# Expert pipeline of the routed MoE: separate progress semaphores per stage, new order of the TensorE stages, third hidden buffer

A Trainium2 kernel in raw Bass, reviewed for correctness before it was run.

## The reference

~~~python
import numpy as np
import jax
import jax.numpy as jnp
def _softmax(x, axis=-1):
    return jax.nn.softmax(x, axis=axis)
def _gelu(x):
    return jax.nn.gelu(x, approximate=True)
def _silu(x):
    return jax.nn.silu(x)
def _sigmoid(x):
    return jax.nn.sigmoid(x)
def _layernorm(x, axis=-1, eps=1e-05):
    m = jnp.mean(x, axis=axis, keepdims=True)
    v = jnp.var(x, axis=axis, keepdims=True)
    return (x - m) / jnp.sqrt(v + eps)
def _scatter_add(tgt, idx, src, axis=0):
    return tgt.at[idx].add(src)
def _segment_sum(src, seg, n):
    return jax.ops.segment_sum(src, seg, n)
kernel_name = 'mk_flamingo_gated_d1_seqx_r4_0a0707'
def setup_inputs(seed: int=0):
    np.random.seed(seed)
    _w = jnp.asarray
    def _rec_inputs():
        import jax
        import jax.numpy as jnp
        _rk = jax.random.key(seed)
        x = 7.22e-05 + 1 * jax.random.normal(jax.random.fold_in(_rk, 1), (4, 1024, 256), jnp.float32)
        _lenS = 1024 - jax.random.randint(jax.random.fold_in(_rk, 7), (4,), 0, max(1, 1024 // 4) + 1, jnp.int32)
        _lenS2 = 154 - jax.random.randint(jax.random.fold_in(_rk, 8), (4,), 0, max(1, 154 // 4) + 1, jnp.int32)
        _ctx_768P = jax.random.normal(jax.random.fold_in(_rk, 11), (4, 16, 192), jnp.float32)
        _ctx_768c = jax.random.dirichlet(jax.random.fold_in(_rk, 511), 0.3 * jnp.ones((16,), jnp.float32), (4, 154))
        _ctx_768t = jnp.einsum('bsk,bkd->bsd', _ctx_768c, _ctx_768P)
        _ctx_768t = _ctx_768t * jax.lax.rsqrt(jnp.mean(jnp.square(_ctx_768t)) + 1e-12) * 0.953939
        ctx_768 = -0.000191848 + 0.999787 * (_ctx_768t + 0.3 * jax.random.normal(jax.random.fold_in(_rk, 611), (4, 154, 192), jnp.float32))
        _validS = jnp.arange(1024)[None, :] < _lenS[:, None]
        _validS2 = jnp.arange(154)[None, :] < _lenS2[:, None]
        _causal = jnp.tril(jnp.ones((1024, 1024), dtype=bool))
        mask_BxS2_bk0 = jnp.logical_not(jnp.broadcast_to(_validS2[:, :], (4, 154)))
        _g = jax.random.normal(jax.random.fold_in(_rk, 9001), (2, 1), jnp.float32)
        _g = jnp.sign(_g) * jnp.maximum(jnp.abs(_g), 1.0) + (_g == 0) * 1.0
        g_xattn = _g[0]
        g_ffn = _g[1]
        return (x, ctx_768, mask_BxS2_bk0, g_xattn, g_ffn)
    x, ctx_768, mask_BxS2_bk0, g_xattn, g_ffn = _rec_inputs()
    def _L0_xattn_setup():
        import jax, jax.numpy as jnp
        import numpy as np
        HEADS = 8
        DIM_HEAD = 64
        QUERY_DIM = 256
        CONTEXT_DIM = 192
        INNER = HEADS * DIM_HEAD
        key = jax.random.key(seed)
        ks = jax.random.split(key, 8)
        b, n, j = (4, 512, 512)
        x = jax.random.normal(ks[0], (b, n, QUERY_DIM), dtype=jnp.float32)
        context = jax.random.normal(ks[1], (b, j, CONTEXT_DIM), dtype=jnp.float32)
        mask = jax.random.randint(ks[2], (b, j), 0, 2).astype(jnp.bool_)
        W_q = jax.random.normal(ks[3], (QUERY_DIM, INNER), dtype=jnp.float32) / np.sqrt(QUERY_DIM)
        W_k = jax.random.normal(ks[4], (CONTEXT_DIM, INNER), dtype=jnp.float32) / np.sqrt(CONTEXT_DIM)
        W_v = jax.random.normal(ks[5], (CONTEXT_DIM, INNER), dtype=jnp.float32) / np.sqrt(CONTEXT_DIM)
        W_o = jax.random.normal(ks[6], (INNER, QUERY_DIM), dtype=jnp.float32) / np.sqrt(INNER)
        b_o = jax.random.normal(ks[7], (QUERY_DIM,), dtype=jnp.float32) * 0.01
        return {'x': x, 'context': context, 'mask': mask, 'W_q': W_q, 'W_k': W_k, 'W_v': W_v, 'W_o': W_o, 'b_o': b_o}
    _L0_xattn_all = _L0_xattn_setup()
    _L0_xattn_in = {k: v for k, v in _L0_xattn_all.items() if k in ('W_q', 'W_k', 'W_v', 'W_o', 'b_o')}
    del _L0_xattn_all
    def _L0_ffn_setup():
        import jax, jax.numpy as jnp
        import numpy as np
        HIDDEN = 256
        MOE_INTER = 128
        SHARED_INTER = 512
        N_EXPERTS = 32
        TOP_K = 6
        N_GROUP = 8
        TOPK_GROUP = 4
        ROUTED_SCALE = 2.5
        def _relu2(x):
            return jnp.square(jax.nn.relu(x))
        def _router(x, gate_w, e_bias):
            T = x.shape[0]
            logits = x.astype(jnp.float32) @ gate_w.astype(jnp.float32).T
            scores = jax.nn.sigmoid(logits)
            sc = scores + e_bias[None, :]
            g = sc.reshape(T, N_GROUP, N_EXPERTS // N_GROUP)
            group_scores = jax.lax.top_k(g, 2)[0].sum(-1)
            group_idx = jax.lax.top_k(group_scores, TOPK_GROUP)[1]
            group_mask = jnp.zeros_like(group_scores).at[jnp.arange(T)[:, None], group_idx].set(1.0)
            score_mask = jnp.repeat(group_mask, N_EXPERTS // N_GROUP, axis=1)
            masked = jnp.where(score_mask > 0, sc, 0.0)
            topk_idx = jax.lax.stop_gradient(jax.lax.top_k(masked, TOP_K)[1])
            topk_w = jnp.take_along_axis(scores, topk_idx, axis=1)
            topk_w = topk_w / (topk_w.sum(-1, keepdims=True) + 1e-20)
            topk_w = topk_w * ROUTED_SCALE
            return (topk_idx, topk_w)
        if __name__ == '__main__':
            out = reference(**setup_inputs())
            print(out.shape, out.dtype)
        key = jax.random.key(seed)
        ks = jax.random.split(key, 6)
        s = 0.02
        return {'hidden_states': jax.random.normal(ks[0], (2, 256, HIDDEN), jnp.float32), 'gate_w': jax.random.normal(ks[1], (N_EXPERTS, HIDDEN), jnp.float32) * s, 'e_bias': jnp.zeros((N_EXPERTS,), jnp.float32), 'up_w': jax.random.normal(ks[2], (N_EXPERTS, MOE_INTER, HIDDEN), jnp.float32) * s, 'down_w': jax.random.normal(ks[3], (N_EXPERTS, HIDDEN, MOE_INTER), jnp.float32) * s, 'shared_up_w': jax.random.normal(ks[4], (SHARED_INTER, HIDDEN), jnp.float32) * s, 'shared_down_w': jax.random.normal(ks[5], (HIDDEN, SHARED_INTER), jnp.float32) * s}
    _L0_ffn_all = _L0_ffn_setup()
    _L0_ffn_in = {k: v for k, v in _L0_ffn_all.items() if k in ('gate_w', 'e_bias', 'up_w', 'down_w', 'shared_up_w', 'shared_down_w')}
    del _L0_ffn_all
    return {'x': x, 'ctx_768': ctx_768, 'mask_BxS2_bk0': mask_BxS2_bk0, 'g_xattn': g_xattn, 'g_ffn': g_ffn, 'L0_xattn_W_q': _L0_xattn_in['W_q'], 'L0_xattn_W_k': _L0_xattn_in['W_k'], 'L0_xattn_W_v': _L0_xattn_in['W_v'], 'L0_xattn_W_o': _L0_xattn_in['W_o'], 'L0_xattn_b_o': _L0_xattn_in['b_o'], 'L0_ffn_gate_w': _L0_ffn_in['gate_w'], 'L0_ffn_e_bias': _L0_ffn_in['e_bias'], 'L0_ffn_up_w': _L0_ffn_in['up_w'], 'L0_ffn_down_w': _L0_ffn_in['down_w'], 'L0_ffn_shared_up_w': _L0_ffn_in['shared_up_w'], 'L0_ffn_shared_down_w': _L0_ffn_in['shared_down_w']}
def reference(x, ctx_768, mask_BxS2_bk0, g_xattn, g_ffn, L0_xattn_W_q, L0_xattn_W_k, L0_xattn_W_v, L0_xattn_W_o, L0_xattn_b_o, L0_ffn_gate_w, L0_ffn_e_bias, L0_ffn_up_w, L0_ffn_down_w, L0_ffn_shared_up_w, L0_ffn_shared_down_w):
    import jax
    import jax.numpy as jnp
    def _L0_xattn_ref(x, context, mask, W_q, W_k, W_v, W_o, b_o):
        import jax, jax.numpy as jnp
        import numpy as np
        HEADS = 8
        DIM_HEAD = 64
        QUERY_DIM = 256
        CONTEXT_DIM = 192
        INNER = HEADS * DIM_HEAD
        b, n, _ = x.shape
        j = context.shape[1]
        scale = DIM_HEAD ** (-0.5)
        q = (x @ W_q).reshape(b, n, HEADS, DIM_HEAD)
        k = (context @ W_k).reshape(b, j, HEADS, DIM_HEAD)
        v = (context @ W_v).reshape(b, j, HEADS, DIM_HEAD)
        sim = jnp.einsum('bihd,bjhd->bhij', q, k) * scale
        max_neg = -jnp.finfo(sim.dtype).max
        sim = jnp.where(mask[:, None, None, :], sim, max_neg)
        attn = jax.nn.softmax(sim, axis=-1)
        out = jnp.einsum('bhij,bjhd->bihd', attn, v).reshape(b, n, INNER)
        return out @ W_o + b_o
    def _L0_ffn_ref(hidden_states, gate_w, e_bias, up_w, down_w, shared_up_w, shared_down_w):
        import jax, jax.numpy as jnp
        import numpy as np
        HIDDEN = 256
        MOE_INTER = 128
        SHARED_INTER = 512
        N_EXPERTS = 32
        TOP_K = 6
        N_GROUP = 8
        TOPK_GROUP = 4
        ROUTED_SCALE = 2.5
        def _relu2(x):
            return jnp.square(jax.nn.relu(x))
        def _router(x, gate_w, e_bias):
            T = x.shape[0]
            logits = x.astype(jnp.float32) @ gate_w.astype(jnp.float32).T
            scores = jax.nn.sigmoid(logits)
            sc = scores + e_bias[None, :]
            g = sc.reshape(T, N_GROUP, N_EXPERTS // N_GROUP)
            group_scores = jax.lax.top_k(g, 2)[0].sum(-1)
            group_idx = jax.lax.top_k(group_scores, TOPK_GROUP)[1]
            group_mask = jnp.zeros_like(group_scores).at[jnp.arange(T)[:, None], group_idx].set(1.0)
            score_mask = jnp.repeat(group_mask, N_EXPERTS // N_GROUP, axis=1)
            masked = jnp.where(score_mask > 0, sc, 0.0)
            topk_idx = jax.lax.stop_gradient(jax.lax.top_k(masked, TOP_K)[1])
            topk_w = jnp.take_along_axis(scores, topk_idx, axis=1)
            topk_w = topk_w / (topk_w.sum(-1, keepdims=True) + 1e-20)
            topk_w = topk_w * ROUTED_SCALE
            return (topk_idx, topk_w)
        if __name__ == '__main__':
            out = reference(**setup_inputs())
            print(out.shape, out.dtype)
        B, S, H = hidden_states.shape
        x = hidden_states.reshape(-1, H)
        T = x.shape[0]
        topk_idx, topk_w = _router(x, gate_w, e_bias)
        combine = jnp.zeros((T, N_EXPERTS), topk_w.dtype).at[jnp.arange(T)[:, None], topk_idx].add(topk_w)
        h = _relu2(jnp.einsum('th,eih->tei', x, up_w))
        h = h * combine[:, :, None]
        moe_out = jnp.einsum('tei,ehi->th', h, down_w)
        shared = _relu2(x @ shared_up_w.T) @ shared_down_w.T
        return (moe_out + shared).reshape(B, S, H)
    x = x + jnp.tanh(g_xattn[0]) * _L0_xattn_ref(_layernorm(x, axis=-1), ctx_768, mask_BxS2_bk0, L0_xattn_W_q, L0_xattn_W_k, L0_xattn_W_v, L0_xattn_W_o, L0_xattn_b_o)
    x = x + jnp.tanh(g_ffn[0]) * _L0_ffn_ref(_layernorm(x, axis=-1), L0_ffn_gate_w, L0_ffn_e_bias, L0_ffn_up_w, L0_ffn_down_w, L0_ffn_shared_up_w, L0_ffn_shared_down_w)
    return x
_drawn_inputs = setup_inputs
def setup_inputs(seed=0):
    import zlib
    import numpy as np
    out = dict(_drawn_inputs(seed))
    spreads = {'L0_ffn_e_bias': (0.0, 0.374)}
    factors = {'L0_xattn_b_o': 8.0, 'L0_ffn_gate_w': 3.297, 'L0_ffn_up_w': 2.71}
    for name, (base, spread) in spreads.items():
        noise = np.random.default_rng([zlib.crc32(name.encode()), seed]).standard_normal(out[name].shape)
        drawn = base * np.exp(spread * noise) if base else spread * noise
        out[name] = jnp.asarray(drawn.astype(out[name].dtype))
    for name, factor in factors.items():
        out[name] = (out[name] * factor).astype(out[name].dtype)
    return out
~~~

## The kernel before

This version passed the check below.

Parts that the change does not touch are left out, as marked.

~~~python
from contextlib import ExitStack
import concourse.bass as bass
from concourse import mybir
F32 = mybir.dt.float32
BF16 = mybir.dt.bfloat16
I32 = mybir.dt.int32
U32 = mybir.dt.uint32
U8 = mybir.dt.uint8
ALU = mybir.AluOpType
ACT = mybir.ActivationFunctionType
AX_X = mybir.AxisListType.X
P = 128
EPS = 1e-5
BIG = 3.0e38
MASKED = 2.0 ** 100
RSQRT_MAGIC = 1597463007.0
ROUTED_SCALE = 2.5
N_TOK, D = 4096, 256
NB, J = 4, 154
NH, DH, INNER = 8, 64, 512
KC, MC = D // P, INNER // P
NE, NG, GE, TOPG, TOPK = 32, 8, 4, 4, 6
NT = N_TOK // P
TB = 4
NBLK = NT // TB
JP = 160
NCH = NH * JP // P
N_WIN = 8
BANK_H = (3, 2, 3)
BANK_0 = (0, 3, 5)
HALVES = ((0, 4), (1, 5), (2, 6), (3, 7))
REGION = N_TOK + P
N_TILES = 224
N_PAIRS = N_TILES // 2
DUMMY = NE * REGION
WIN = P + J + P
V_SIZE = N_WIN * P
V_AT = NT * D
K_AT = V_AT + NB * V_SIZE
PROB_AT = K_AT + MC * NB * J
Q_AT = PROB_AT + NCH * P
ATT_AT = Q_AT + MC * P
TAIL = NE * 512
RING_BANKS = (0, 1, 2, 3, 4, 5, 7)
FIRST_Q = 11
HEAD_ORDER = ((0, 0), (1, 1), (0, 1), (1, 2), (2, 2), (3, 3), (2, 3), (3, 4), (4, 5), (5, 6), (4, 6), (5, 7), (6, 7),
              (7, 8), (6, 8), (7, 9))
C_EYE, C_IOTA, C_BASE, C_TRI, C_CUM, C_TILE, C_EXP, C_SEG, C_PAD, C_DST = 0, 128, 160, 192, 320, 448, 672, 673, 674, 675
C_UP = C_DST + TB * TOPK
PAUSE = 320
WARM = 32
R_ID, R_W, R_TO, R_BASE, ROW = D, D + TOPK, D + 2 * TOPK, D + 3 * TOPK, D + 3 * TOPK + 2
GAP, FULL = 5, 3
DVE_NORM = tuple(t for t in range(10, NT) if t % 4 in (2, 3))
ACT_NORM = tuple(t for t in range(10, NT) if t % 4 in (0, 1))
ROW_0 = DUMMY - TOPK * N_TOK
EARLY, EARLY_PAIRS, XT_EARLY = 10, 14, 16
SEG_END = (EARLY, EARLY, 12, 16, 20, 24, 28, 30, 31, NT)
NSEG = len(SEG_END)
NTAB = -(-NSEG // 4)
C_ALL = C_UP + 4 * NTAB
TABLES = [(4 * a, min(4, NSEG - 4 * a) * NE) for a in range(NTAB)]
DONE = [-(-((TOPK * P * t + NE * (P - 1)) // P) // 2) for t in SEG_END[:-1]]
assert (TOPK * P * EARLY - NE * (P - 1)) // P >= 2 * EARLY_PAIRS
PART_READY = {0: DONE[1], EARLY: DONE[2], 12: DONE[3], 16: DONE[4], 20: DONE[5], 24: DONE[6]}
PART_LOAD = {DONE[1] + 5 + 11 * t // 5: t for t in range(24)}
PART_LOAD.update({DONE[6] + 5 + 2 * i: 24 + i for i in range(4)})
STORED = sum(p + 13 < N_PAIRS for p in PART_LOAD)
N_EARLY, N_LAST = len(PART_LOAD), NT - SEG_END[6]
ROWS_T, UP, DOWN = 1, 3, 5
LATE = [(i, s) for i in range(FULL, NBLK) for s in range(8) if i >= GAP or s >= 4][:-2 * TB]
SHARED_STEP = {1 + 27 * k // 7: task for k, task in enumerate(LATE)}
LAST = NBLK - 1
def flamingo_block(nc, x, x_t, ctx_t, mask, g_xattn, g_ffn, w_q, w_k, w_v, w_o, b_o, gate_t, e_bias,
                   w_sh, w_moe, consts, out):
    x_tiles = x.rearrange("(t p) d -> p t d", p=P)
    out_tiles = out.rearrange("(t p) d -> t p d", p=P)
    rows = nc.dram_tensor("routed_rows", [DUMMY + NE * P + P, ROW], F32, kind="Internal").ap()
    parts = nc.dram_tensor("token_parts", [TOPK * N_TOK + N_TILES * P, D], F32, kind="Internal").ap()
    part_tiles = parts[0:TOPK * N_TOK, :].rearrange("(t p k) d -> t p (k d)", p=P, k=TOPK)
    with ExitStack() as ctx:
        def sb(name, shape, dt):
            return ctx.enter_context(nc.sbuf_tensor(name, shape, dt))
        def sem(name):
            return ctx.enter_context(nc.semaphore(name))
        ps = ctx.enter_context(nc.psum_tensor("ps", [P, 8, 512], F32))
        x_all = sb("x_all", [P, NT, D], F32)
# ... lines 88 to 117 left out
        x_n1 = sb("x_n1", [P, 2, D], F32)
        x1t = sb("x1t", [P, KC, P], F32)
        mean_w = x1t[:, 1, :]
        q_t = [big[:, Q_AT:ATT_AT].rearrange("p (m n) -> p m n", m=MC),
               x_n1[:, :, :].rearrange("p a d -> p (a d)").rearrange("p (m n) -> p m n", m=MC)]
        x_n2 = sb("x_n2", [P, 8, ROW], F32)
        mid = sb("mid", [P, 12 * ROW + 2 * 1024], F32)
        ring = mid[:, 0:12 * ROW].rearrange("p (r j d) -> p r j d", r=6, j=2)
        hid = sb("hid", [P, 2, 4, TB * P], F32)
        h_late = hid[:, 1, :, :]
        h_odd = big[:, TAIL:TAIL + 4 * TB * P].rearrange("p (s n) -> p s n", s=4)
        h_shared = [h_late, h_odd] * 3 + [h_late, h_late]
        x_n2b = big[:, TAIL + 4 * TB * P:TAIL + 4 * TB * P + TB * ROW].rearrange("p (t d) -> p t d", t=TB)
        hid_0 = hid[:, 0, :, :].rearrange("p s n -> p (s n)")
        att = sb("att", [P, 3 * NCH * P], F32)
        prob = [att[:, 0:NCH * P], att[:, NCH * P:2 * NCH * P], big[:, PROB_AT:Q_AT]]
        x_n2c = att[:, 0:TB * ROW].rearrange("p (t d) -> p t d", t=TB)
        prob_t = att[:, 2 * NCH * P:3 * NCH * P]
        xt_late = att[:, 0:1024].rearrange("p (r n) -> p r n", r=2)
        h_t = att[:, 1616:2128].rearrange("p (r n) -> p r n", r=2)
        w_up = [att[:, i:i + 512].rearrange("p (j n) -> p j n", j=2) for i in (1104, 2128)]
        x2t = [a.rearrange("p (c n) -> p c n", c=KC) for a in (
            hid_0[:, 0:1024], hid_0[:, 1024:2048], mid[:, 0:1024], mid[:, 1024:2048], mid[:, 2048:3072],
            mid[:, 12 * ROW:12 * ROW + 1024], mid[:, 12 * ROW + 1024:12 * ROW + 2048], att[:, 2816:3840])]
        sums = big[:, 0:N_LAST * TOPK * D].rearrange("p (r k d) -> p r k d", r=N_LAST, k=TOPK)
        parts_sb = [a.rearrange("p (k d) -> p k d", k=TOPK) for a in (
            big[:, TAIL:TAIL + TOPK * D], big[:, TAIL + TOPK * D:TAIL + 2 * TOPK * D],
            x_n2[:, :, :].rearrange("p t d -> p (t d)")[:, 0:TOPK * D])]
        nmax = sb("nmax", [P, 2, NH], F32)
        esum = sb("esum", [P, 2, NH], F32)
        rsum = sb("rsum", [P, 2, NH], F32)
        exp_t = sb("exp_t", [P, P], F32)
        score = sb("score", [P, TB, NE], F32)
        biased = sb("biased", [P, TB, NE], F32)
        mx = sb("mx", [P, TB, 16], F32)
        mn = sb("mn", [P, TB, 16], F32)
        grp = sb("grp", [P, 4, TB, NG], F32)
# ... lines 155 to 186 left out
        spill = x_n1[:, 1, 0:N_TILES]
        tiles_c = x1t[:, 0, 0:4 * NTAB].rearrange("p (s a n) -> p s a n", s=2, a=NTAB)
        inside = att[:, 1536:1536 + NTAB * 256].rearrange("p (a n) -> p a n", a=NTAB)
        skip_m = sb("skip_m", [P, NTAB * P], F32)
        tiles_bf = sb("tiles_bf", [P, NTAB, 2], BF16)
# ... lines 192 to 250 left out
        s_lg = sem("logits_psum")
        s_le = sem("logits_exp")
        s_lt = sem("logits_exp_t_psum")
        s_sel = sem("selection_ready")
        s_rk = sem("rank_psum")
        s_rkr = sem("rank_taken")
        s_slot = sem("slots_ready")
        s_sca = [sem(f"rows_scattered_{i}") for i in range(3)]
        s_cnt = sem("counts_psum")
        s_til = sem("tiles_ready")
        s_cum = sem("tiles_cumulated_psum")
        s_pst = sem("tile_compare_ready")
        s_tab = sem("tile_table_psum")
        s_end = sem("expert_ends_ready")
        s_row = sem("tile_table_ready")
        s_zf = sem("padding_cleared")
        s_ld = [sem(f"rows_loaded_{i}") for i in range(6)]
        s_step = sem("expert_steps_done")
        s_xts = sem("rows_t")
        s_ewu = sem("expert_up_weights_copied")
        s_eht = sem("expert_hidden_t")
        s_ey = [sem(f"expert_out_by_{e}") for e in ("act", "dve")]
        s_pick = sem("row_weights_ready")
        s_ys = [sem(f"expert_out_scattered_{i}") for i in range(8)]
        s_pl = [sem(f"parts_loaded_{i}") for i in range(3)]
        s_pl2 = [sem(f"late_parts_loaded_{i}") for i in range(N_LAST)]
        s_pp = sem("parts_psum")
        s_pause = sem("scatter_paused")
        s_fin = sem("tile_finished")
        s_st = sem("output_stored")
        norm_sets = [x_n2[:, 0:TB, :], x_n2[:, TB:2 * TB, :], x_n2b, x_n2c]
        def normed_blk(b):
            return norm_sets[b % 3 if b < NBLK - 1 else 3]
        def normed(t):
            return normed_blk(t // TB)[:, t % TB, :]
        def x2t_bank(b, j):
            return 5 if j == 0 else 6 if b < NBLK - 1 else 4
        def down_bank(t):
            return 4 if t >= NT - TB and t % 2 else 5
        def up_bank(i, s):
            return 4 if i < LAST else s
# ... lines 292 to 305 left out
        def _(sp):
# ... lines 307 to 334 left out
            sp.wait_ge(s_end, 1)
            regs = [[sp.alloc_register(f"sp_row_{i}_{j}") for j in range(4)] for i in range(4)]
            def pad_ends(q):
                sp.load(regs[q % 4], end_i[0:1, 4 * q:4 * q + 4])
                for j in range(4):
                    at = sp.snap(regs[q % 4][j], min_val=0, max_val=DUMMY)
                    sp.dma_start(rows[bass.ds(at, P), :], pad_row[:]).then_inc(s_zf, 16)
            for q in range(6):
                pad_ends(q)
            for i in range(3):
                sp.wait_ge(s_sca[i], 16 * 24)
            sp.wait_ge(s_row, 1)
            sp.wait_ge(s_up, 4 * 4)
            def load_rows(p):
                if p % 2 == 0:
                    sp.load(regs[p // 2 % 4], row_i[0:1, 2 * p:2 * p + 4])
                if p >= 6:
                    sp.wait_ge(s_step, ROWS_T + p - 6)
                    sp.wait_ge(s_pick, (p - 6) // 2 + 1)
                for j in range(2):
                    at = sp.snap(regs[p // 2 % 4][p % 2 * 2 + j], min_val=0, max_val=DUMMY + NE * P)
                    sp.dma_start(ring[:, p % 6, j, :], rows[bass.ds(at, P), :]).then_inc(s_ld[p % 6], 16)
            def store(t):
                sp.wait_ge(s_fin, t + 1)
                sp.dma_start(out_tiles[t], x_all[:, t, :]).then_inc(s_st, 16)
            for p in range(N_PAIRS):
                if p == 2048 // (2 * ROW):
                    sp.wait_ge(s_up, 4 * 5)
                if p == 6:
                    for q in range(6, NE // 4):
                        pad_ends(q)
                if p == EARLY_PAIRS:
                    for i in range(3):
                        sp.wait_ge(s_sca[i], 16 * 24 * len(range(i, NBLK, 3)))
                    sp.wait_ge(s_zf, 16 * (NE + 1))
                load_rows(p)
                if p - 13 in PART_LOAD:
                    store(PART_LOAD[p - 13])
            sp.wait_ge(s_step, DOWN + N_PAIRS - 1)
            for i in range(N_LAST):
                t = NT - N_LAST + i
                if t == NT - 1:
                    for u in range(STORED, NT - N_LAST):
                        store(u)
                if t in SEG_END:
                    done = DONE[SEG_END.index(t) + 1] if t < SEG_END[-2] else N_PAIRS
                    for j in range(8):
                        sp.wait_ge(s_ys[j], 32 * -(-(done - j) // 8))
                sp.dma_start(sums[:, i, :, :].rearrange("p k d -> p (k d)"), part_tiles[NT - N_LAST + i]).then_inc(s_pl2[i], 16)
            sp.wait_ge(s_st, 16 * NT)
        @block.gpsimd
        def _(pool):
            nc.gpsimd.memset(ones_bf[:], 1.0).then_inc(s_ones, 1)
            for c in range(2):
                nc.gpsimd.memset(ctx_w[:, c, :, 0:P], 0.0)
                nc.gpsimd.memset(ctx_w[:, c, :, P + J:WIN], 0.0)
# ... lines 391 to 398 left out
            nc.gpsimd.memset(mean_w, 1.0 / D).then_inc(s_clr, 1)
            pool.wait_ge(s_ready, 1)
            def add_bias(t):
                pool.wait_ge(s_var, t // 2 + 1)
                nc.gpsimd.tensor_tensor(x_all[:, t, :], x_all[:, t, :], bias_o[:], ALU.add).then_inc(s_xb, 1)
            for t in range(8):
                add_bias(t)
            def normalise(T):
                pool.wait_ge(s_rs, T + 1)
                p3 = prob[T % 3].rearrange("p (h j) -> p h j", h=NH)[:, :, 0:J]
                nc.gpsimd.tensor_tensor(p3, p3, rsum[:, T % 2, :].unsqueeze(2).broadcast_to([P, NH, J]),
                                        ALU.mult).then_inc(s_pn, 1)
            paused = [0]
            def pause():
                if paused[0]:
                    pool.wait_ge(s_pause, paused[0])
                else:
                    pool.wait_ge(s_xb, NT)
                paused[0] += 1
                nc.gpsimd.memset(bias_o[:].bitcast(BF16)[:, 0:PAUSE], 0.0).then_inc(s_pause, 1)
            def scatter(i):
                t, k = i // TOPK, i % TOPK
                if t % TB == 0 and k == 0:
                    pool.wait_ge(s_slot, t // TB + 1)
                nc.gpsimd.indirect_dma_start(
                    rows, bass.IndirectOffsetOnAxis(ap=slots[:, t, k:k + 1], axis=0), normed(t), None
                ).then_inc(s_sca[t // TB % 3], 16)
            def slot_step(T, k):
                if k == 0:
                    pool.wait_ge(s_hq, T + 2)
                elif k == 1 and T < NT:
                    pool.wait_ge(s_sc, T + 1)
                elif k == 2:
                    pool.wait_ge(s_ptp, 2 * T - 3)
                elif k == 3:
                    pool.wait_ge(s_av, T - 2)
                elif k == 4:
                    pool.wait_ge(s_ptp, 2 * T - 2)
                elif k == 5:
                    pool.wait_ge(s_pt, 3 * T - 3)
            for T in range(11):
                if T < 10:
                    normalise(T)
                if T < 8:
                    for t in range(8 + 3 * T, 11 + 3 * T):
                        add_bias(t)
            for T in range(11, NT + 2):
                for k in range(TOPK):
                    slot_step(T, k)
                    scatter((T - 11) * TOPK + k)
            for i in range((NT + 2 - 11) * TOPK, NT * TOPK):
                scatter(i)
                pause()
            bound = pool.to_reg(TOPK * N_TOK - 1)
            for p in range(N_PAIRS):
                pool.wait_ge(s_ey[p % 2], p // 2 + 1)
                pool.wait_ge(s_step, min(DOWN + p + 2, N_PAIRS + 4))
                for j in range(2):
                    nc.gpsimd.indirect_dma_start(
                        parts, bass.IndirectOffsetOnAxis(ap=place[:, p // 2 % 8, p % 2 * 2 + j:p % 2 * 2 + j + 1], axis=0),
                        y_sb[p % 8][:, j * D:(j + 1) * D], None,
                        bounds_check=bound, oob_is_err=False).then_inc(s_ys[p % 8], 16)
        @block.scalar
        def _(act):
            A = nc.scalar
            act.dma_start(gates[:, 0:1], g_xattn.partition_broadcast(P)).then_inc(s_const, 16)
            act.dma_start(gates[:, 1:2], g_ffn.partition_broadcast(P)).then_inc(s_const, 16)
            act.dma_start(cst[:], consts).then_inc(s_const, 16)
            act.dma_start(bias_o[:], b_o.partition_broadcast(P)).then_inc(s_const, 16)
            act.dma_start(bias_e[:], e_bias.partition_broadcast(P)).then_inc(s_const, 16)
            act.dma_start(gate_w[:], gate_t).then_inc(s_const, 16)
            act.dma_start(mask_u8, mask.rearrange("b j -> (b j)").partition_broadcast(P)).then_inc(s_mrow, 16)
            def save_q(T):
                act.wait_ge(s_hq, T + 1)
# ... lines 473 to 492 left out
            def exps(T, q):
                if q < 2:
                    act.wait_ge(s_max, 2 * T + q + 1)
                if q == 0 and T >= 3:
                    act.wait_ge(s_ptp, 2 * T - 4)
                for i in range(BANK_H[q]):
# ... lines 499 to 508 left out
            def save_prob_t(T, g):
                if g <= 1:
                    act.wait_ge(s_ptp, 2 * T + g + 1)
                if g == 0 and T >= 1:
                    act.wait_ge(s_hq, T + 4)
                n = 256 if g == 2 else 512
# ... lines 515 to 518 left out
            def hidden(i, s):
                act.wait_ge(s_up, 4 * i + s + 1)
                if s == 0 and i >= 2:
                    act.wait_ge(s_dn, 2 * (i - 1))
                h = h_shared[i][:, s, :]
# ... lines 524 to 545 left out
            for T in range(NT + 3):
# ... lines 547 to 550 left out
                if 2 <= T < NT + 2:
                    save_prob_t(T - 2, 0)
                if T % 4 == 3 and T >= 7:
                    save_x2t((T - 7) // 4, 0)
                    save_x2t((T - 7) // 4, 1)
# ... lines 556 to 566 left out
                        save_prob_t(T - 2, 1)
                        save_prob_t(T - 2, 2)
                if T - 1 in ACT_NORM:
                    normalise(T - 1)
                if T % 4 == 3 and T >= 7:
                    logits_exp((T - 7) // 4)
            act.wait_ge(s_av, NT)
            for i in range(2):
                for s in range(4):
                    hidden(i, s)
            save_x2t(7, 0)
            save_x2t(7, 1)
            logits_exp(7)
            for i in range(2, GAP):
                for s in range(4):
                    hidden(i, s)
            def save_rows_t(p):
                act.wait_ge(s_step, ROWS_T + p)
                if p == 0:
                    act.wait_ge(s_sca[2], 16 * 24 * 2)
                if p == XT_EARLY:
                    act.wait_ge(s_sca[1], 16 * 24 * 3)
                A.activation(xt(p), ps[:, p % 2, :], ACT.Copy).then_inc(s_xts, 1)
            regs = [[act.alloc_register(f"act_exp_{i}_{j}") for j in range(4)] for i in range(2)]
            def copy_up(p):
                if p == 0:
                    act.wait_ge(s_row, 1)
                    for i in range(3):
                        act.wait_ge(s_we[i], 16)
                if p % 2 == 0:
                    act.load(regs[p // 2 % 2], exp_i[0:1, 2 * p:2 * p + 4])
                for j in range(2):
                    e = act.snap(regs[p // 2 % 2][p % 2 * 2 + j], min_val=0, max_val=NE - 1)
                    ins = A.activation(w_up[p % 2][:, j, :], w_exp[:, bass.ds(e, 1), 0:256].rearrange("p a n -> p (a n)"), ACT.Copy)
                ins.then_inc(s_ewu, 1)
            def save_out(p):
                act.wait_ge(s_step, DOWN + p)
                act.wait_ge(s_pick, p // 2 + 1)
                if p == 6:
                    act.wait_ge(s_sca[1], 16 * 24 * 2)
                if p >= 8:
                    act.wait_ge(s_ys[p % 8], 32 * (p // 8))
                for j in range(2):
                    ins = A.activation(y_sb[p % 8][:, j * D:(j + 1) * D], ps[:, 6, j * D:(j + 1) * D], ACT.Copy,
                                       scale=pair_w[:, p // 2 % 8, j, 0:1])
                ins.then_inc(s_ey[0], 1)
            def load_parts(t):
                if t in PART_READY:
                    for i in range(8):
                        act.wait_ge(s_ys[i], 32 * -(-(PART_READY[t] - i) // 8))
                if t == 0:
                    act.wait_ge(s_dn2, 4)
                if t >= 3:
                    act.wait_ge(s_fin, t - 2)
                act.dma_start(parts_sb[t % 3].rearrange("p k d -> p (k d)"), part_tiles[t]).then_inc(s_pl[t % 3], 16)
            for p in range(2):
                save_rows_t(p)
                copy_up(p)
            for p in range(N_PAIRS + 2):
                if p + 2 < N_PAIRS:
                    save_rows_t(p + 2)
                    copy_up(p + 2)
                if p >= 2 and p % 2 == 0:
                    save_out(p - 2)
                if p in SHARED_STEP and SHARED_STEP[p][1] < 4:
                    hidden_late(*SHARED_STEP[p])
                if p in PART_LOAD:
# ... lines 634 to 640 left out
        def _(dve):
            V = nc.vector
# ... lines 643 to 703 left out
            def maxima(T, q):
# ... lines 705 to 707 left out
                V.tensor_reduce(nmax[:, T % 2, h:h + n], ps[:, q, 0:n * J].rearrange("p (a j) -> p a j", a=n),
                                op=ALU.max, axis=AX_X, negate=True)
            def scale_maxima(T, a, b):
                dve.drain()
# ... lines 712 to 727 left out
            def norm_out(b):
                mv, y = mv2[:, b % 2 * TB:(b % 2 + 1) * TB, :], rstd2[:]
                a, half, tmp = [nwt[:, i, 0:TB] for i in range(3)]
                r, w = normed_blk(max(b - 1, 0)), weight[:]
                dve.drain()
                V.tensor_scalar(a, mv[:, :, 1], EPS, None, ALU.add)
# ... lines 734 to 770 left out
                for i in range(TB):
                    T = TB * b + i
# ... lines 773 to 790 left out
            def router_groups():
                dve.drain()
                V.tensor_tensor(mx[:], biased[:, :, 0:NE:2], biased[:, :, 1:NE:2], ALU.max)
                V.tensor_tensor(mn[:], biased[:, :, 0:NE:2], biased[:, :, 1:NE:2], ALU.min)
                dve.drain()
                V.tensor_tensor(first, mx[:, :, 0:16:2], mx[:, :, 1:16:2], ALU.max)
                V.tensor_tensor(other, mx[:, :, 0:16:2], mx[:, :, 1:16:2], ALU.min)
                V.tensor_tensor(low, mn[:, :, 0:16:2], mn[:, :, 1:16:2], ALU.max)
                dve.drain()
                V.tensor_tensor(other, other, low, ALU.max)
                dve.drain()
                V.tensor_tensor(group_2[:, :, 0:NG], first, other, ALU.add)
                dve.drain()
            def router_select(b):
                for i in range(TB):
                    V.max(best[:, i, :], group_2[:, i, :])
                dve.drain()
                V.memset(best[:, :, TOPG:8], -BIG)
# ... lines 809 to 820 left out
                for i in range(TB):
                    V.max(best[:, i, :], masked[:, i, :])
                dve.drain()
                V.memset(best[:, :, TOPK:8], -BIG)
# ... lines 825 to 829 left out
            def router_slots(b):
# ... lines 831 to 840 left out
                for i in range(TB):
                    V.max(best[:, i, :], key[:, i, :])
                dve.drain()
                V.tensor_copy(normed_blk(b)[:, :, R_ID:R_ID + TOPK], best[:, :, 0:TOPK])
# ... lines 845 to 878 left out
            for T in range(NT + 3):
                if T < NT:
# ... lines 881 to 884 left out
                    scale_maxima(T, BANK_0[1], NH)
                if T % 4 == 0 and T >= 8:
                    residual_add(T - 3)
                    router_groups()
# ... lines 889 to 898 left out
                if T >= 3:
                    if T % 4 or T < 8:
                        residual_add(T - 3)
                    residual_stats(T - 3)
                if T % 4 == 1 and T >= 9:
                    router_slots((T - 9) // 4)
                if T == NT + 2:
                    V.memset(x_n2c[:, :, R_BASE:ROW], 0.0)
                if T % 4 == 2 and T >= 6:
                    norm_out((T - 6) // 4)
                if T % 4 == 0 and T >= 8:
                    router_select((T - 8) // 4)
                if T < NT:
                    invert(T)
                if T % 4 == 3 and T >= 7:
                    router_scores((T - 7) // 4)
            add_shared(0, 0)
# ... lines 916 to 956 left out
            add_shared(2, 1)
            def pick_rows(q):
                for p in (2 * q, 2 * q + 1):
                    dve.wait_ge(s_ld[p % 6], 32 * (p // 6 + 1))
                    if q >= 8:
                        dve.wait_ge(s_ys[p % 8], 32 * (p // 8 - 1))
                r = ring[:, 2 * q % 6:2 * q % 6 + 2, :, :].rearrange("p a j d -> p (a j) d")
                V.tensor_tensor(is_e[:], r[:, :, R_ID:R_ID + TOPK], tile_key[:, 4 * q:4 * q + 4].unsqueeze(2).broadcast_to([P, 4, TOPK]),
                                ALU.is_equal)
                V.tensor_tensor(to_spill[:], r[:, :, R_BASE], spill[:, 4 * q:4 * q + 4], ALU.mult)
                dve.drain()
                V.tensor_tensor(pick[:], r[:, :, R_W:R_W + 2 * TOPK].rearrange("p a (c k) -> p a c k", c=2),
                                is_e[:].unsqueeze(2).broadcast_to([P, 4, 2, TOPK]), ALU.mult)
                dve.drain()
                V.tensor_reduce(pair_w[:, q % 8, :, :], pick[:], op=ALU.add, axis=AX_X)
                dve.drain()
                V.tensor_tensor(place[:, q % 8, :], pair_w[:, q % 8, :, 1], to_spill[:], ALU.add).then_inc(s_pick, 1)
            def relu_square(p):
                dve.wait_ge(s_step, UP + p)
                h, r = ps[:, 2 + p % 2, 0:256], relu[p % 2]
                V.tensor_scalar(r, h, 0.0, None, ALU.max)
                dve.drain()
                V.scalar_tensor_tensor(h_t[:, p % 2, :], h, 0.0, r, ALU.max, ALU.mult).then_inc(s_eht, 1)
            def save_out(p):
                dve.wait_ge(s_step, DOWN + p)
                if p == 7:
                    dve.wait_ge(s_sca[2], 16 * 24 * 2)
                if p >= 8:
                    dve.wait_ge(s_ys[p % 8], 32 * (p // 8))
                w = pair_w[:, p // 2 % 8, 2:4, 0]
                V.tensor_tensor(y_sb[p % 8].rearrange("p (j d) -> p j d", j=2),
                                ps[:, 7, :].rearrange("p (j d) -> p j d", j=2),
                                w.unsqueeze(2).broadcast_to([P, 2, D]), ALU.mult).then_inc(s_ey[1], 1)
            def add_parts(t, step):
                g = parts_sb[t % 3]
                if step == 0:
                    dve.wait_ge(s_pl[t % 3], 16 * (t // 3 + 1))
                    V.tensor_tensor(g[:, 0:3, :], g[:, 0:3, :], g[:, 3:6, :], ALU.add)
                elif step == 1:
                    V.tensor_tensor(g[:, 0, :], g[:, 0, :], g[:, 1, :], ALU.add)
                    V.tensor_tensor(x_all[:, t, :], x_all[:, t, :], g[:, 2, :], ALU.add)
                else:
                    V.tensor_tensor(x_all[:, t, :], x_all[:, t, :], g[:, 0, :], ALU.add).then_inc(s_fin, 1)
            for p in range(N_PAIRS + 2):
                if p < N_PAIRS:
                    relu_square(p)
                if p >= 3 and p % 2:
                    save_out(p - 2)
                if p % 2 == 0 and p < N_PAIRS:
                    pick_rows(p // 2)
                if p in SHARED_STEP and SHARED_STEP[p][1] >= 4:
                    add_late(TB * SHARED_STEP[p][0] + SHARED_STEP[p][1] - 4)
                for step in (2, 1, 0):
                    if p - 3 - step in PART_LOAD:
                        add_parts(PART_LOAD[p - 3 - step], step)
                        dve.drain()
            for p, t in PART_LOAD.items():
                for step in range(3):
                    if p + 3 + step > N_PAIRS + 1:
                        add_parts(t, step)
                        dve.drain()
            for t in range(NT - TB, NT):
                add_late(t)
            dve.drain()
            for t in range(NT - N_LAST, NT):
                g = sums[:, t - NT + N_LAST, :, :]
                dve.wait_ge(s_pl2[t - NT + N_LAST], 16)
# ... lines 1024 to 1030 left out
        def _(pe):
            M = nc.tensor.matmul
# ... lines 1033 to 1037 left out
            def queries(T):
                if T % 8 == 0:
                    pe.wait_ge(s_xt[T // 8], 16)
                if T >= 1:
                    pe.wait_ge(s_q, T)
                if T >= 9 and T % TB == 1:
                    pe.wait_ge(s_x2t, 2 * ((T - 9) // TB) + 2)
                for m in range(MC):
# ... lines 1046 to 1049 left out
            for g, (kind, b, n) in enumerate(groups):
# ... lines 1051 to 1059 left out
                else:
                    if b == 0 and n == 0:
                        pe.wait_ge(s_wv, 16)
                    for w in range(4 * n, 4 * n + 4):
# ... lines 1064 to 1114 left out
            def probs_t(T, g):
# ... lines 1116 to 1124 left out
                elif g == 2:
                    pe.wait_ge(s_pt, 3 * T + 1)
                for c in range(4 * g, min(4 * g + 4, NCH)):
                    ins = nc.tensor.transpose(ps[:, (3, 4, 3)[g], c % 4 * P:(c % 4 + 1) * P],
                                              prob[T % 3][:, c * P:(c + 1) * P], ident)
# ... lines 1130 to 1151 left out
            def normed_2_t(b, j):
                pe.wait_ge(s_xn2, TB * b + 2 * j + 2)
                if j == 1 and b < NBLK - 1:
                    pe.wait_ge(s_q, min(TB * b + 9, NT))
                elif j == 1:
                    pe.wait_ge(s_pt, 3 * NT)
                elif b >= 1:
                    pe.wait_ge(s_rkr, b)
                for i in range(2):
                    T = TB * b + 2 * j + i
# ... lines 1162 to 1187 left out
            def up(i, s):
                if i == 0 and s == 0:
                    pe.wait_ge(s_sh, 16)
                    pe.wait_ge(s_exp, 3 * NT)
                if i == 0 and s == 3:
                    pe.wait_ge(s_pt, 3 * NT)
                if s == 0:
# ... lines 1195 to 1232 left out
            for T in range(NT + 3):
# ... lines 1234 to 1240 left out
                if 2 <= T < NT + 2:
                    probs_t(T - 2, 0)
                if T % 4 == 3 and T >= 7:
                    normed_2_t((T - 7) // 4, 0)
                    normed_2_t((T - 7) // 4, 1)
                if T >= 3:
                    attn_out(T - 3)
                if T % 4 == 1 and T >= 9:
                    ranks((T - 9) // 4)
                if 2 <= T < NT + 2:
                    probs_t(T - 2, 1)
                    probs_t(T - 2, 2)
                if T + 2 < NT:
                    ins = queries(T + 2)
                    if T < 2:
                        ins.then_inc(s_hq, 1)
                if T % 4 == 3 and T >= 7:
                    logits((T - 7) // 4)
                if 2 <= T < NT + 2:
                    heads_out(T - 2)
                if T % 4 == 3 and T >= 7:
                    logits_t((T - 7) // 4)
            for s in range(4):
# ... lines 1264 to 1311 left out
            regs = [[pe.alloc_register(f"pe_exp_{i}_{j}") for j in range(4)] for i in range(2)]
            def rows_t(p):
                pe.wait_ge(s_ld[p % 6], 32 * (p // 6 + 1))
                if p == 0:
# ... lines 1316 to 1321 left out
            def expert(p, j):
                return pe.snap(regs[p // 2 % 2][p % 2 * 2 + j], min_val=0, max_val=NE - 1)
            def expert_up(p):
                pe.wait_ge(s_xts, p + 1)
                pe.wait_ge(s_ewu, p + 1)
                for j in range(2):
                    for c in range(KC):
                        ins = M(ps[:, 2 + p % 2, j * P:(j + 1) * P], w_up[p % 2][:, j, c * P:(c + 1) * P],
                                xt(p)[:, j * 256 + c * P:j * 256 + (c + 1) * P],
                                start=c == 0, stop=c == KC - 1, skip_group_check=True)
                return ins
            def expert_down(p):
                if p % 2 == 0:
                    pe.load(regs[p // 2 % 2], exp_i[0:1, 2 * p:2 * p + 4])
                pe.wait_ge(s_eht, p + 1)
                if p < 2:
                    pe.wait_ge(s_acc, 2 * FULL - 1 + p)
                else:
                    pe.wait_ge(s_ey[p % 2], p // 2)
                for j in range(2):
                    e = expert(p, j)
                    ins = M(ps[:, 6 + p % 2, j * D:(j + 1) * D], h_t[:, p % 2, j * P:(j + 1) * P],
                            w_exp[:, bass.ds(e, 1), 256:512].rearrange("p a n -> p (a n)"),
                            start=True, stop=True, skip_group_check=True)
                return ins
            rows_t(0).then_inc(s_step, 1)
            rows_t(1).then_inc(s_step, 1)
            for p in range(N_PAIRS + 2):
                if p >= 2:
                    last = expert_down(p - 2)
                if p < N_PAIRS:
                    last = expert_up(p)
                if p + 2 < N_PAIRS:
                    last = rows_t(p + 2)
                last.then_inc(s_step, 1)
                if p in SHARED_STEP:
                    i, s = SHARED_STEP[p]
                    if s < 4:
                        up_late(i, s)
                    else:
                        down_late(TB * i + s - 4)
            for s in range(4):
                if s in (0, 2):
                    pe.wait_ge((s_xts, s_eht)[s // 2], N_PAIRS)
                up_late(LAST, s)
            for t in range(NT - TB, NT):
                down_late(t)
            for t in range(N_LAST):
                pe.wait_ge(s_pl2[t], 16)
                for k in range(2, TOPK):
                    ins = M(ps[:, t, 0:D], ident, sums[:, t, k, :], start=k == 2, stop=k == TOPK - 1)
                ins.then_inc(s_pp, 1)
_INS = ["x", "x_t", "ctx_t", "mask", "g_xattn", "g_ffn", "w_q", "w_k", "w_v", "w_o", "b_o", "gate_t", "e_bias",
        "w_sh", "w_moe", "consts"]
def kernel(x, ctx_768, mask_BxS2_bk0, g_xattn, g_ffn, L0_xattn_W_q, L0_xattn_W_k, L0_xattn_W_v, L0_xattn_W_o,
# ... lines 1377 to 1427 left out
    for name in _INS:
        a = np.ascontiguousarray(arrays[name])
        feeds[f"in_{name}"] = a
        args.append(nc.dram_tensor(f"in_{name}", a.shape, mybir.dt.from_np(a.dtype), kind="ExternalInput").ap())
    out = nc.dram_tensor("out", arrays["x"].shape, F32, kind="ExternalOutput").ap()
# ... lines 1433 to 1436 left out
~~~

## The change

The single progress counter `s_step` is split into `s_rt`, `s_eu` and `s_ed`, so each consumer waits only for the transpose, up projection or down projection it needs. In each TensorE trip the up projection and the next row transpose now precede the down projection of two pairs earlier, so TensorE need not stall on VectorE's squared ReLU. The hidden activations get a third buffer in the finished `x1t` space, because a down projection may now trail by one more step.

~~~diff
--- before.py
+++ after.py
@@ -66,9 +66,8 @@
 PART_LOAD = {DONE[1] + 5 + 11 * t // 5: t for t in range(24)}
 PART_LOAD.update({DONE[6] + 5 + 2 * i: 24 + i for i in range(4)})
 STORED = sum(p + 13 < N_PAIRS for p in PART_LOAD)
 N_EARLY, N_LAST = len(PART_LOAD), NT - SEG_END[6]
-ROWS_T, UP, DOWN = 1, 3, 5
 LATE = [(i, s) for i in range(FULL, NBLK) for s in range(8) if i >= GAP or s >= 4][:-2 * TB]
 SHARED_STEP = {1 + 27 * k // 7: task for k, task in enumerate(LATE)}
 LAST = NBLK - 1
 def flamingo_block(nc, x, x_t, ctx_t, mask, g_xattn, g_ffn, w_q, w_k, w_v, w_o, b_o, gate_t, e_bias,
@@ -133,9 +132,9 @@
         prob = [att[:, 0:NCH * P], att[:, NCH * P:2 * NCH * P], big[:, PROB_AT:Q_AT]]
         x_n2c = att[:, 0:TB * ROW].rearrange("p (t d) -> p t d", t=TB)
         prob_t = att[:, 2 * NCH * P:3 * NCH * P]
         xt_late = att[:, 0:1024].rearrange("p (r n) -> p r n", r=2)
-        h_t = att[:, 1616:2128].rearrange("p (r n) -> p r n", r=2)
+        h_t = [att[:, 1616:1872], att[:, 1872:2128], x1t[:, :, :].rearrange("p c n -> p (c n)")]
         w_up = [att[:, i:i + 512].rearrange("p (j n) -> p j n", j=2) for i in (1104, 2128)]
         x2t = [a.rearrange("p (c n) -> p c n", c=KC) for a in (
             hid_0[:, 0:1024], hid_0[:, 1024:2048], mid[:, 0:1024], mid[:, 1024:2048], mid[:, 2048:3072],
             mid[:, 12 * ROW:12 * ROW + 1024], mid[:, 12 * ROW + 1024:12 * ROW + 2048], att[:, 2816:3840])]
@@ -264,9 +263,11 @@
         s_end = sem("expert_ends_ready")
         s_row = sem("tile_table_ready")
         s_zf = sem("padding_cleared")
         s_ld = [sem(f"rows_loaded_{i}") for i in range(6)]
-        s_step = sem("expert_steps_done")
+        s_rt = sem("rows_transposed_psum")
+        s_eu = sem("expert_up_psum")
+        s_ed = sem("expert_down_psum")
         s_xts = sem("rows_t")
         s_ewu = sem("expert_up_weights_copied")
         s_eht = sem("expert_hidden_t")
         s_ey = [sem(f"expert_out_by_{e}") for e in ("act", "dve")]
@@ -348,9 +349,9 @@
             def load_rows(p):
                 if p % 2 == 0:
                     sp.load(regs[p // 2 % 4], row_i[0:1, 2 * p:2 * p + 4])
                 if p >= 6:
-                    sp.wait_ge(s_step, ROWS_T + p - 6)
+                    sp.wait_ge(s_rt, p - 5)
                     sp.wait_ge(s_pick, (p - 6) // 2 + 1)
                 for j in range(2):
                     at = sp.snap(regs[p // 2 % 4][p % 2 * 2 + j], min_val=0, max_val=DUMMY + NE * P)
                     sp.dma_start(ring[:, p % 6, j, :], rows[bass.ds(at, P), :]).then_inc(s_ld[p % 6], 16)
@@ -369,9 +370,9 @@
                     sp.wait_ge(s_zf, 16 * (NE + 1))
                 load_rows(p)
                 if p - 13 in PART_LOAD:
                     store(PART_LOAD[p - 13])
-            sp.wait_ge(s_step, DOWN + N_PAIRS - 1)
+            sp.wait_ge(s_ed, N_PAIRS)
             for i in range(N_LAST):
                 t = NT - N_LAST + i
                 if t == NT - 1:
                     for u in range(STORED, NT - N_LAST):
@@ -451,9 +452,9 @@
                 pause()
             bound = pool.to_reg(TOPK * N_TOK - 1)
             for p in range(N_PAIRS):
                 pool.wait_ge(s_ey[p % 2], p // 2 + 1)
-                pool.wait_ge(s_step, min(DOWN + p + 2, N_PAIRS + 4))
+                pool.wait_ge(s_ed, min(p + 3, N_PAIRS))
                 for j in range(2):
                     nc.gpsimd.indirect_dma_start(
                         parts, bass.IndirectOffsetOnAxis(ap=place[:, p // 2 % 8, p % 2 * 2 + j:p % 2 * 2 + j + 1], axis=0),
                         y_sb[p % 8][:, j * D:(j + 1) * D], None,
@@ -580,9 +581,9 @@
             for i in range(2, GAP):
                 for s in range(4):
                     hidden(i, s)
             def save_rows_t(p):
-                act.wait_ge(s_step, ROWS_T + p)
+                act.wait_ge(s_rt, p + 1)
                 if p == 0:
                     act.wait_ge(s_sca[2], 16 * 24 * 2)
                 if p == XT_EARLY:
                     act.wait_ge(s_sca[1], 16 * 24 * 3)
@@ -599,9 +600,9 @@
                     e = act.snap(regs[p // 2 % 2][p % 2 * 2 + j], min_val=0, max_val=NE - 1)
                     ins = A.activation(w_up[p % 2][:, j, :], w_exp[:, bass.ds(e, 1), 0:256].rearrange("p a n -> p (a n)"), ACT.Copy)
                 ins.then_inc(s_ewu, 1)
             def save_out(p):
-                act.wait_ge(s_step, DOWN + p)
+                act.wait_ge(s_ed, p + 1)
                 act.wait_ge(s_pick, p // 2 + 1)
                 if p == 6:
                     act.wait_ge(s_sca[1], 16 * 24 * 2)
                 if p >= 8:
@@ -971,15 +972,15 @@
                 V.tensor_reduce(pair_w[:, q % 8, :, :], pick[:], op=ALU.add, axis=AX_X)
                 dve.drain()
                 V.tensor_tensor(place[:, q % 8, :], pair_w[:, q % 8, :, 1], to_spill[:], ALU.add).then_inc(s_pick, 1)
             def relu_square(p):
-                dve.wait_ge(s_step, UP + p)
+                dve.wait_ge(s_eu, p + 1)
                 h, r = ps[:, 2 + p % 2, 0:256], relu[p % 2]
                 V.tensor_scalar(r, h, 0.0, None, ALU.max)
                 dve.drain()
-                V.scalar_tensor_tensor(h_t[:, p % 2, :], h, 0.0, r, ALU.max, ALU.mult).then_inc(s_eht, 1)
+                V.scalar_tensor_tensor(h_t[p % 3], h, 0.0, r, ALU.max, ALU.mult).then_inc(s_eht, 1)
             def save_out(p):
-                dve.wait_ge(s_step, DOWN + p)
+                dve.wait_ge(s_ed, p + 1)
                 if p == 7:
                     dve.wait_ge(s_sca[2], 16 * 24 * 2)
                 if p >= 8:
                     dve.wait_ge(s_ys[p % 8], 32 * (p // 8))
@@ -999,12 +1000,12 @@
                     V.tensor_tensor(x_all[:, t, :], x_all[:, t, :], g[:, 0, :], ALU.add).then_inc(s_fin, 1)
             for p in range(N_PAIRS + 2):
                 if p < N_PAIRS:
                     relu_square(p)
+                if p % 2 == 0 and p < N_PAIRS:
+                    pick_rows(p // 2)
                 if p >= 3 and p % 2:
                     save_out(p - 2)
-                if p % 2 == 0 and p < N_PAIRS:
-                    pick_rows(p // 2)
                 if p in SHARED_STEP and SHARED_STEP[p][1] >= 4:
                     add_late(TB * SHARED_STEP[p][0] + SHARED_STEP[p][1] - 4)
                 for step in (2, 1, 0):
                     if p - 3 - step in PART_LOAD:
@@ -1339,22 +1340,21 @@
                 else:
                     pe.wait_ge(s_ey[p % 2], p // 2)
                 for j in range(2):
                     e = expert(p, j)
-                    ins = M(ps[:, 6 + p % 2, j * D:(j + 1) * D], h_t[:, p % 2, j * P:(j + 1) * P],
+                    ins = M(ps[:, 6 + p % 2, j * D:(j + 1) * D], h_t[p % 3][:, j * P:(j + 1) * P],
                             w_exp[:, bass.ds(e, 1), 256:512].rearrange("p a n -> p (a n)"),
                             start=True, stop=True, skip_group_check=True)
                 return ins
-            rows_t(0).then_inc(s_step, 1)
-            rows_t(1).then_inc(s_step, 1)
+            rows_t(0).then_inc(s_rt, 1)
+            rows_t(1).then_inc(s_rt, 1)
             for p in range(N_PAIRS + 2):
+                if p < N_PAIRS:
+                    expert_up(p).then_inc(s_eu, 1)
+                if p + 2 < N_PAIRS:
+                    rows_t(p + 2).then_inc(s_rt, 1)
                 if p >= 2:
-                    last = expert_down(p - 2)
-                if p < N_PAIRS:
-                    last = expert_up(p)
-                if p + 2 < N_PAIRS:
-                    last = rows_t(p + 2)
-                last.then_inc(s_step, 1)
+                    expert_down(p - 2).then_inc(s_ed, 1)
                 if p in SHARED_STEP:
                     i, s = SHARED_STEP[p]
                     if s < 4:
                         up_late(i, s)
~~~

## The check

The check is the build for the chip, then a run in the instruction-level simulator with its race detector on. The run must end, and the outputs must be finite and agree with the reference within bounds. The ways it can end:

A. it passes
B. a data race: two accesses to the same memory (SBUF, PSUM or DRAM) that nothing orders, a PSUM bank conflict among them
C. a semaphore race: a wait that different increments can meet, or an increment or clear that is not ordered with a wait and can change what the wait sees
D. deadlock or hang: instructions wait on each other for ever, whether the build finds the cycle, the simulator stops, or the run times out
E. NaN or inf turns up in an output or on the way
F. wrong values: finite, but they differ from the reference by more than the check allows
G. a read of memory that was never written or still holds another tile's data, or an access out of bounds
H. the build refuses the kernel: no space, an operand or instruction that the hardware rules do not allow, or a check of the builder such as low-precision accumulation
I. the chip stops the program with an error

## The review, before the run

**Counts.** `rows_t(p)` makes `s_rt` p+1, `expert_up(p)` makes `s_eu` p+1, and `expert_down(p)` makes `s_ed` p+1. The rewritten waits match:
- `s_rt >= p - 5` covers `rows_t(p-6)` before a ring slot is reloaded.
- `s_ed >= min(p + 3, N_PAIRS)` is the old wait for `down(p+2)`, clamped to the last.
- The closing `s_ed >= N_PAIRS` is reached, since the loop runs to `N_PAIRS + 1`.
- Each new semaphore has one incrementing engine, so no semaphore race is visible.

**Deadlock.** `up(p)` needs ACT's `copy_up(p)`. Before it, the newest `save_out` that ACT has to finish is at most `save_out(p-5)`, whose `down(p-5)` ran in PE trip p-3. The pool's wait for `down(p+2)` needs `save_out(p)`, whose own wait for an output scatter is for scatter p-8. No cycle found.

**`h_t`, three slots.** `relu_square(p)` overwrites the slot read by `down(p-3)`. That down runs in trip p-1, before `up(p)`, so `s_eu >= p + 1` covers it. The shapes agree: each slot has 256 columns, and `x1t` flattens to 256. `mean_w` and `tiles_c` live in `x1t` but belong to the startup and tile-table phases. The first write there is `relu_square(2)`, after `s_row`.

**`xt` and `w_up`, two slots.** ACT rewrites them after `s_rt >= p + 1`. `rows_t(p)` follows `up(p-2)` in the PE stream, so this is safe.

**Banks 0 and 1.** `rows_t(p)` follows `up(p-2)`, which waited for `s_xts >= p-1`. The order is kept.

**Banks 6 and 7.** `expert_down` still waits for `s_ey[p % 2]`.

**DVE reorder.** `pick_rows` runs on even trips and `save_out` on odd ones, so the swap changes nothing.

**Banks 2 and 3: least trust.** `expert_up(p)` writes `ps[:, 2 + p % 2, ...]`. VectorE reads the previous contents in `relu_square(p-2)`, twice: in the `tensor_scalar`, then in the `scalar_tensor_tensor` that increments `s_eht`. So `up(p)` must follow `s_eht >= p - 1`.

`expert_up` waits only for `s_xts` and `s_ewu`, both from ACT. In the old order `expert_down(p-2)` ran first in the same trip, and its `pe.wait_ge(s_eht, p + 1)` gave `s_eht >= p-1`. Now `up(p)` comes first, and the newest such wait behind it is `down(p-3)`, giving only `s_eht >= p-2`. The needed release is one short.

With p = 2: PE runs `up(0)`, `rows_t(2)`, `up(1)`, `rows_t(3)`, then `up(2)`. The first `s_eht` wait in the expert stream is `expert_down(0)`, now after `up(2)`. `up(2)` overwrites bank 2 while `relu_square(0)` may still be reading it.

Indirect paths do not close it:
- ACT's `save_rows_t(p)` waits for `s_rt`, PE's own progress. Its earlier `save_out` reaches back to pair p-5 at best.
- SP's loads depend on `s_pick`, which for `rows_t(p+1)` reaches DVE trip p-5 or earlier.
- The `s_ey` wait of `down(p-3)` proves `save_out(p-5)`, in DVE trip p-3 at the latest.
- Shared tasks come only every third or fourth trip, and those that wait for VectorE are tied to older `add_late` steps.

The part of `rows_t` not shown could hide a wait, but it was written for the old order and had no reason to wait for `s_eht`.

`h_t` was tripled, but the up banks stayed at two with no release wait. The Trainium skill's PSUM page says that TensorE writing while VectorE reads one bank and quadrant is a collision, so timing luck is no defence. A race detector should report this write after read before any value is compared.

**Numerics.** The arithmetic is unchanged.

A 10%, B 80%, C 1%, D 3%, E 1%, F 2%, G 1%, H 1%, I 1%

Forecast: B

## The result

The version failed with a data race.

~~~text
PsumBankConflict: PSUM bank conflict (core 0): PE WRITE(ps) and the earlier DVE READ(ps) both use PSUM bank 2, partitions 0-31, and nothing orders them: the earlier instruction is DVE instruction #1017 and engine PE is only synchronized with DVE instructions through #1013. Two engines may not access one 2048-byte PSUM bank within the same 32-partition quadrant at the same time, reads included and whether or not their bytes overlap (here partitions 0-127 on DVE and 0-127 on PE): the bank is one single-ported RAM per partition and the hardware does not arbitrate. On trn2 the NEFF runs to completion and NRT reports TRAINIUM_NC_ERROR_TYPE_PSUM_COLLISION (NRT_EXEC_COMPLETED_WITH_ERR, code 1004), a colliding read can return corrupted data and a colliding Activation or DVE write is mostly dropped; measured for every pairing of a PE write, an Activation read or write and a DVE read or write in one block, clean across quadrants and across banks. Order the two with a semaphore wait, or put them on different banks. (neuron-cc's scheduler fences such pairs, in a pass concourse does not run; Tile serializes the accesses to each PSUM bank.)
Prior Instruction I-8995 : DVE TensorScalarPtr out=[dt.float32@att_set+1616:[[3840, 128], [1, 256]]] in=[dt.float32@ps_set+1024:[[4096, 128], [1, 256]], 0, dt.float32@hot_set:[[768, 128], [1, 256]]] op0=AluOpType.max reverse0=False op1=AluOpType.mult reverse1=False apply_transpose=False is_tensor_scalar_addr=False is_scalar_tensor_tensor=True is_tensor_tensor_scan=False negate_second_output=False  update:S[expert_hidden_t]++1
Current Instruction I-13107 :  PE Matmult wait:S[expert_up_weights_copied]>=3 out=[dt.float32@ps_set+1024:[[4096, 128], [1, 128]]] in=[dt.float32@big_set+18432:[[19968, 128], [1, 128]], dt.float32@att_set+1104:[[3840, 128], [1, 128]]] start_tensor_calc=True stop_tensor_calc=False tile_size=(128, 128) tile_position=(0, 0) 
~~~

## The repair

A later version passed the same check. Against the failing version:

~~~diff
--- before.py
+++ after.py
@@ -1319,18 +1319,20 @@
                     for c in range(KC):
                         ins = nc.tensor.transpose(ps[:, p % 2, j * 256 + c * P:j * 256 + (c + 1) * P],
                                                   ring[:, p % 6, j, c * P:(c + 1) * P], ident)
                 return ins
             def expert(p, j):
                 return pe.snap(regs[p // 2 % 2][p % 2 * 2 + j], min_val=0, max_val=NE - 1)
             def expert_up(p):
                 pe.wait_ge(s_xts, p + 1)
                 pe.wait_ge(s_ewu, p + 1)
+                if p >= 2:
+                    pe.wait_ge(s_eht, p - 1)
                 for j in range(2):
                     for c in range(KC):
                         ins = M(ps[:, 2 + p % 2, j * P:(j + 1) * P], w_up[p % 2][:, j, c * P:(c + 1) * P],
                                 xt(p)[:, j * 256 + c * P:j * 256 + (c + 1) * P],
                                 start=c == 0, stop=c == KC - 1, skip_group_check=True)
                 return ins
             def expert_down(p):
                 if p % 2 == 0:
                     pe.load(regs[p // 2 % 2], exp_i[0:1, 2 * p:2 * p + 4])
~~~

## Why

**The fault.** `expert_up(p)` writes `ps[:, 2 + p % 2, ...]`, so pairs p and p-2 share an up bank. VectorE reads that bank in `relu_square(p-2)`, and its second read increments `s_eht`:

`V.scalar_tensor_tensor(h_t[p % 3], h, 0.0, r, ALU.max, ALU.mult).then_inc(s_eht, 1)`

A safe `up(p)` therefore has to follow `s_eht >= p - 1`. `expert_up` itself waits only for `s_xts` and `s_ewu`, both incremented by ScalarE.

Before the change the ordering came from elsewhere. Each TensorE trip ran `expert_down(p - 2)` first, and its `pe.wait_ge(s_eht, p + 1)` became `s_eht >= p - 1` for pair p-2. That wait protected the operand `h_t`, but by program order it also released the bank for `up(p)`.

The change moved the down projection behind the up projection. The newest `s_eht` wait ahead of `up(p)` is now that of `down(p-3)`, which gives only `s_eht >= p - 2`. It is one short.

**How the message comes about.**
- The PE instruction carries `wait:S[expert_up_weights_copied]>=3`. `expert_up(p)` waits for p + 1, so p is 2.
- It writes `ps_set+1024`. A bank is 512 fp32, so this is bank 2. `start_tensor_calc=True` and columns 0 to 127 make it the first matmul of `up(2)`.
- The DVE instruction writes `att_set+1616`, slot 0 of `h_t`, so its pair is a multiple of 3. It reads bank 2, so the pair is even. Only pair 0 fits before `up(2)`, so it is the last instruction of `relu_square(0)`.
- From trip 0 on, TensorE's order of the expert stages is `up(0)`, `rows_t(2)`, `up(1)`, `rows_t(3)`, `up(2)`, `rows_t(4)`, and only then `down(0)` with the first `s_eht` wait of the expert stream. The tool accordingly finds PE synchronised with DVE only through #1013, while the read is #1017.

**The repair.** It adds two lines to `expert_up`:

`if p >= 2:`
`    pe.wait_ge(s_eht, p - 1)`

For p = 2 this waits for the increment carried by the very instruction the tool named. The earlier `tensor_scalar` read precedes it on VectorE, with `dve.drain()` between. For later p the same arithmetic covers the previous reader of the bank. This is a cure: the write really comes after the last read. The only wait inside `relu_square(p-2)` is for `up(p-2)`, which is earlier in TensorE's order, and the version with the new wait ran to its end, so no deadlock came of it.

**What has nothing to do with it.** The split of `s_step` into `s_rt`, `s_eu` and `s_ed`, the rewritten waits and the swap of `pick_rows` with `save_out` all stand unchanged in the version that passed. So does the three-slot `h_t`, which the new order needs: with two slots, `relu_square(p)` could overwrite what `down(p-2)` has yet to read. The extra slot protects SBUF and does nothing for banks 2 and 3.

**Not settled.** The check stopped at the first conflict. That later trips lacked the order too follows from the arithmetic on the printed lines, not from a run. No run shows whether the values would have been wrong, or what the new order gains in time once the wait is there.

## On a chip

It could do harm: the Trainium skill's PSUM page says that a TensorE write and a VectorE read in one bank and quadrant at once end with status 1004 and that colliding reads mostly get wrong data; the tool message gives the same status and says that such a read can return corrupted data. Even without an exact overlap, the code would let `up(2)` replace values that `relu_square(0)` has still to read. How often the two would meet in time on a chip is not shown.

## The review in hindsight

The review was right, down to bank, pair and reader: it named `up(2)` writing bank 2 against `relu_square(0)`. The deciding step was to ask what releases each up bank instead of stopping at the new counts. It wrote the need as `s_eht >= p - 1`, then found the newest wait on TensorE's path, "`down(p-3)`, giving only `s_eht >= p-2`".

It also checked that ScalarE's, SP's and `s_ey`'s chains do not supply the missing order indirectly. The places it passed as safe, among them the three `h_t` slots, the split counters and the DVE swap, remained unchanged in the version that passed. No real flaw is seen. Its clearing of `rows_t` and of the shared tasks rested partly on lines left out above, and it said so for `rows_t`.

## What to carry to other kernels

When stages on one engine are reordered, list for every buffer and bank the wait that releases it, and check whether that wait sits in the stage itself or was inherited from a stage that used to run first. A wait that guards one operand may, through program order, also guard a PSUM bank. Adding a slot to one buffer of a pipeline does not deepen the others: recount the slots of each against the new distance between its writer and its last reader.
